# A change to a kernel

A Trainium2 kernel in raw Bass. Each change is traced through the code before it is run; then its result is given, and at the end why.

## The inputs

From the reference program:

~~~python
kernel_name = 'mk_flamingo_gated_d2_seqx_r4_6a84ba'
~~~

The reference program's inputs, by name, type and shape:

~~~text
x: float32 [16, 128, 256]
ctx_1024: float32 [16, 128, 256]
mask_BxSxS2_ff1: float32 [16, 128, 128]
g_xattn: float32 [2]
g_ffn: float32 [2]
L0_xattn_igate_w: float32 [8, 768]
L0_xattn_igate_b: float32 [8]
L0_xattn_fgate_w: float32 [8, 768]
L0_xattn_fgate_b: float32 [8]
L0_xattn_ln_scale: float32 [256]
L0_ffn_router_w: float32 [8, 256]
L0_ffn_expert_bias: float32 [8]
L0_ffn_w1: float32 [8, 512, 256]
L0_ffn_w3: float32 [8, 512, 256]
L0_ffn_w2: float32 [8, 256, 512]
L0_ffn_sw1: float32 [2, 512, 256]
L0_ffn_sw3: float32 [2, 512, 256]
L0_ffn_sw2: float32 [2, 256, 512]
L1_xattn_Wq: float32 [256, 256]
L1_xattn_bq: float32 [256]
L1_xattn_Wk: float32 [256, 256]
L1_xattn_bk: float32 [256]
L1_xattn_Wv: float32 [256, 256]
L1_xattn_bv: float32 [256]
L1_ffn_router_w: float32 [16, 256]
L1_ffn_correction_bias: float32 [16]
L1_ffn_gate_w: float32 [16, 256, 64]
L1_ffn_up_w: float32 [16, 256, 64]
L1_ffn_down_w: float32 [16, 64, 256]
L1_ffn_shared_gate_w: float32 [512, 256]
L1_ffn_shared_up_w: float32 [512, 256]
L1_ffn_shared_down_w: float32 [256, 512]
~~~

## The kernel

This version passes the check below. Parts that the changes do not touch are left out, as marked.

~~~python
from contextlib import ExitStack
import math
import numpy as np
import concourse.bass as bass
from concourse import mybir
F32 = mybir.dt.float32
F32R = mybir.dt.float32r
U32 = mybir.dt.uint32
I32 = mybir.dt.int32
ALU = mybir.AluOpType
ACT = mybir.ActivationFunctionType
AX = mybir.AxisListType
ds = bass.ds
B, S, D = 16, 128, 256
KT = D // 128
T = B * S
CH = 4
NCH = B // CH
NH0, DH0 = 8, 32
NH1, DH1 = 16, 16
HID = 512
HT = HID // 128
E0, NSH0 = 8, 2
# ... lines 24 to 30 left out
CELL_EPS = 1e-6
ROOT0 = math.sqrt(DH0)
BIG = 1e30
# ... lines 34 to 40 stand in the diff
for _name, _n in (("ID", 128), ("PEN", 128), ("BD0", 4), ("PAR", 2), ("REV", 16), ("EPS", 1), ("LNR", 1), ("ONE", 1),
                  ("TRI", 128), ("ONES", 128), ("KEEP", 128), ("STEP", B), ("TILE", NT)):
    C[_name] = _cols
    _cols += _n
C_ID, C_PEN, C_BD0, C_PAR, C_REV, C_EPS, C_LNR, C_ONE, C_TRI, C_ONES, C_KEEP, C_STEP, C_TILE = C.values()
C_END = _cols
def front(nc, X, XNT, ctxT_all, val, cst, small, loads, wg, bg, xn, AT, ET, m_dram, v_loaded, expo0, mrow1, m_first):
    half = CH // 2
    with ExitStack() as ctx:
        sb = lambda n, s, d=F32: ctx.enter_context(nc.sbuf_tensor("g_" + n, s, d))
        numbers = []
        def sem(n):
            handle = ctx.enter_context(nc.semaphore("g_" + n))
            numbers.append(handle.num)
            return handle
        pb = lambda n: ctx.enter_context(nc.psum_tensor("g_" + n, [128, 512], F32))
# ... lines 57 to 64 left out
        turned = [[pb(f"tp{p}{k}") for k in range(KT)] for p in range(2)]
        gate_ps, tok_ps, row_ps, back_ps = pb("gate_ps"), pb("tok_ps"), pb("row_ps"), pb("back_ps")
        x_loaded, ctx_loaded = [sem(f"x_loaded{c}") for c in range(NCH)], sem("ctx_loaded")
        cst_loaded, w_loaded, small_loaded = sem("cst_loaded"), sem("w_loaded"), sem("small_loaded")
# ... lines 69 to 77 left out
        block = ctx.enter_context(nc.Block())
        @block.sync
        def _(sp):
            x, ctxT, ctx_dram, consts = loads
            part = lambda c: slice(c * CH, (c + 1) * CH)
            tokens = lambda c: slice(c * 512, (c + 1) * 512)
# ... lines 84 to 87 left out
            sp.dma_start(wg_sb[:], wg).then_inc(w_loaded, 16)
            sp.dma_start(bg_sb[:], bg).then_inc(w_loaded, 16)
            for c in range(NCH):
                sp.dma_start(ctxT_all[:, :, tokens(c)], ctxT[:, :, tokens(c)]).then_inc(ctx_loaded, 16)
            for dst, src in small:
                sp.dma_start(dst, src).then_inc(small_loaded, 16)
# ... lines 94 to 103 left out
        def _(pool):
            pool.wait_ge(w_loaded, 32)
# ... lines 106 to 248 left out
def cell(nc, X, XNT, ctxT_all, val, v_loaded, m_dram, cst, AT, ET, g_in, g_tanh, lns, ln_tanh, tiles, h, hmv, hstd,
# ... lines 250 to 252 left out
    PIECES = 8
    EARLY = 5
    with ExitStack() as ctx:
        sb = lambda n, s, d=F32: ctx.enter_context(nc.sbuf_tensor("c_" + n, s, d))
        sem = lambda n: ctx.enter_context(nc.semaphore("c_" + n))
        two = lambda f, n, *a: [f(f"{n}{p}", *a) for p in range(2)]
        one_col = sb("one_col", [128, KT, DH0])
        oT = two(sb, "oT", [128, KT + 1, 128])
# ... lines 261 to 263 left out
        score = ctx.enter_context(nc.psum_tensor("c_score", [128, 4 * 512], F32))
# ... lines 265 to 271 left out
        block = ctx.enter_context(nc.Block())
        def wait(eng, counter, value):
            if value > 0:
                eng.wait_ge(counter, value)
# ... lines 276 to 329 left out
        def _(pe):
# ... lines 331 to 341 left out
            def values(i):
                pe.wait_ge(cmat_ready, i + 1)
                for q in range(2):
                    s = 2 * i + q
                    if i == 0:
                        pe.wait_ge(v_loaded, 16)
                        pe.wait_ge(ones_ready, 1)
                    wait(pe, oT_ready, s - 1)
                    for k in range(KT):
                        for r in range(4):
                            n = 4 * k + r
                            pe.matmul(pvT[q][32 * r:32 * r + 32, k * 128:(k + 1) * 128], val[:, s, n * DH0:(n + 1) * DH0],
                                      cmat[i % 2][:, q, k, r], start=True, stop=True, skip_group_check=True)
                    for x in range(2):
                        for r in range(4):
                            n = 2 * r + x
                            last = pe.matmul(pvT[q][32 * r:32 * r + 32, KT * 128:(KT + 1) * 128], one_col[:, x],
                                             cmat[i % 2][:, q, n // 4, n % 4], start=(x == 0), stop=(x == 1),
                                             skip_group_check=True)
                    last.then_inc(pv_ready, 1)
            def turn_back(i):
                wait(pe, h_ready, i)
                for q in range(2):
                    pe.wait_ge(oT_ready, 2 * i + q + 1)
                    for k in range(KT + 1):
                        at = q * D + k * 128 if k < KT else 512 + q * 128
# ... lines 368 to 377 left out
        def _(act):
            act.activation(g_tanh[:], g_in[:], ACT.Tanh).then_inc(tanh_ready, 1)
            def keep_out(i):
                for q in range(2):
                    act.wait_ge(pv_ready, 2 * i + q + 1)
                    wait(act, back_ready, i)
                    act.copy(oT[q][:].rearrange("p k t -> p (k t)"), pvT[q][:, 0:(KT + 1) * 128]).then_inc(oT_ready, 1)
            for i in range(PAIRS):
                wait_expo(act, i)
                wait(act, cmat_ready, i - 1)
                for q in range(2):
                    for k in range(KT):
                        for r in range(4):
                            at = (2 * i + q) * NH0 + 4 * k + r
# ... lines 392 to 455 left out
def attention_tiles(nc):
    t = {}
    with ExitStack() as ctx:
        def sb(n, s, d=F32, on=ctx):
            t[n] = on.enter_context(nc.sbuf_tensor("a_" + n, s, d))
# ... lines 461 to 465 left out
        for n, shape in (("bq4", [128, KT]), ("bkm", [128, 2, KT]), ("bvt", [128, D]), ("nmx0", [128, 4, 4]), ("nmx1", [128, 4, 4]),
                         ("rs", [128, NH1]), ("stats2", [128, B, 6]), ("mean_var2", [128, B, 2]), ("std2", [128, B]),
                         ("rstd2", [128, B]), ("shift2", [128, B])):
# ... lines 469 to 478 left out
        sb("rw_raw", [128, KT * E1])
        sb("rw", [128, 2, KT, E1], F32R)
# ... lines 481 to 484 left out
        sb("eb", [128, E1])
# ... lines 486 to 490 left out
            sb(n, [128, CH, G1])
        sb("largest", [128, CH, 8])
# ... lines 493 to 515 stand in the diff
    U = NB1 * HT
    NU = NCH * U
    PREP0 = B - CH - 1
    with ExitStack() as ctx:
        sem = lambda n: sems.enter_context(nc.semaphore("a_" + n))
        pb = lambda n, k=1: ctx.enter_context(nc.psum_tensor("a_" + n, [128, 512 * k], F32))
        two = lambda f, n, *a: [f(f"{n}{p}", *a) for p in range(2)]
        pair = lambda n: [t[n + "0"], t[n + "1"]]
        XNT, hi, lo, w, bqk, bq4, bkm, bv, bvt, rs, picked = (
            t[n] for n in ("XNT", "hi", "lo", "w", "bqk", "bq4", "bkm", "bv", "bvt", "rs", "picked"))
        stats2, mean_var2, std2, rstd2, shift2 = (t[n] for n in ("stats2", "mean_var2", "std2", "rstd2", "shift2"))
        rw_raw, rw, stats, mean_var, std, rstd, shift, eb = (
# ... lines 528 to 534 left out
        prT, oT, xn = [t[f"prT{g}"] for g in range(4)], t["oT"], t["xn"]
        raw, cb, hhi, hlo = pair("raw"), pair("cb"), pair("hhi"), pair("hlo")
# ... lines 537 to 543 left out
        turned = two(pb, "turned")
# ... lines 545 to 552 left out
        gate = [score[:, 1024 * q:1024 * q + 512] for q in range(2)]
        up = [score[:, 1024 * q + 512:1024 * q + 1024] for q in range(2)]
        y_bank = [turned[0], turned[1], out_ps]
        raw_loaded, rw_loaded, split_done = two(sem, "raw_loaded"), sem("rw_loaded"), sem("split_done")
# ... lines 557 to 559 left out
        xn_turned, hi_ready, lo_ready = sem("xn_turned"), sem("hi_ready"), sem("lo_ready")
        logits_ready, sum_ready, sig_ready = sem("logits_ready"), sem("sum_ready"), sem("sig_ready")
        comb_ready, comb_turned, comb_kept, comb_stored = (sem("comb_ready"), sem("comb_turned"), sem("comb_kept"),
                                                           sem("comb_stored"))
        cb_loaded, cb_used = two(sem, "cb_loaded"), two(sem, "cb_used")
        gu_ready, gu_free, silu_ready = sem("gu_ready"), sem("gu_free"), sem("silu_ready")
        hid_ready, hhi_ready, hlo_ready = sem("hid_ready"), sem("hhi_ready"), sem("hlo_ready")
        h_used, y_free, stored = sem("h_used"), sem("y_free"), sem("stored")
# ... lines 568 to 580 left out
        nth = {part: n + 1 for n, part in enumerate(parts)}
# ... lines 582 to 594 left out
        def wait_bank(eng, part):
            at = lambda part_: bank_nth.get(part_, 7)
# ... lines 597 to 603 left out
        def wait(eng, counter, value):
            if value > 0:
                eng.wait_ge(counter, value)
# ... lines 607 to 615 left out
        def _(sp):
            for p in range(2):
                sp.wait_ge(y_stored[p], 16 * ((NT + 1 - p) // 2))
# ... lines 619 to 623 left out
            sp.dma_start(rw_raw[:], rw_dram.rearrange("p k e -> p (k e)")).then_inc(rw_loaded, 16)
            sp.dma_start(eb[:], eb_dram.rearrange("(o n) -> o n", o=1).broadcast_to([128, E1])).then_inc(rw_loaded, 16)
            sp.dma_start(raw[0][:], w1_dram[0]).then_inc(raw_loaded[0], 16)
            for c in range(2, NCH):
                p = c % 2
                sp.wait_ge(proj_ready, nth[(c - 2, "v", 1)])
# ... lines 630 to 757 left out
            def values(s, g):
                c, j = s // CH, s % CH
                if g == 0:
                    wait_kept(pe, (c, "v", j // 2))
                    wait(pe, o_ready, s)
                wait_prT(pe, s, g)
                for i in range(4):
                    head = 8 * (i // 2) + 2 * g + i % 2
                    last = pe.matmul(out_ps[32 * i:32 * i + 32, g * 128:(g + 1) * 128], v1[c % 2][:, j, head],
                                     prT[g][:, i], start=True, stop=True, skip_group_check=True)
                last.then_inc(pv_ready, 1)
# ... lines 769 to 1051 left out
        def _(dve):
# ... lines 1053 to 1236 left out
            def last_block_lo(third):
                dve.wait_ge(block_hi, 1 if third == 0 else 2)
                cols = slice(third * WN // 3, (third + 1) * WN // 3)
                dve.tensor_tensor(blocks[2][1][:, cols], raw[1][:, cols], blocks[2][0][:, cols].bitcast(F32), ALU.subtract
                                  ).then_inc(block_lo, 1)
            def hidden(u):
                c, n = u // U, u % U
                b, ht, q = n // HT, n % HT, u % 2
                if b == 0:
                    dve.wait_ge(silu_ready, u + 1)
                    dve.tensor_tensor(hid[q], act_g[q], up[q], ALU.mult).then_inc(gu_free, 1)
                else:
# ... lines 1249 to 1255 left out
                    dve.wait_ge(silu_ready, u + 1)
                    dve.tensor_tensor(hid[q], hid[q], act_g[q], ALU.mult).then_inc(gu_free, 1)
                dve.drain().then_inc(hid_ready, 1)
                dve.wait_ge(hhi_ready, u + 1)
                dve.tensor_tensor(hlo[q][:], hid[q], hhi[q][:].bitcast(F32), ALU.subtract).then_inc(hlo_ready, 1)
            def add_chunk(c):
                dve.wait_ge(h_used, (c + 1) * U)
                for j in range(CH):
# ... lines 1264 to 1266 left out
                    if j % 2 == 1:
                        last.then_inc(y_free, 1)
# ... lines 1269 to 1352 left out
def top1(dve, src, oh, mx, rev, shape):
# ... lines 1354 to 1359 left out
    dve.drain()
    dve.tensor_reduce(mx, oh, AX.X, ALU.max)
# ... lines 1362 to 1368 stand in the diff
    HALF = CH // 2
    LATE = (2, 3)
    with ExitStack() as ctx:
        sb = lambda n, s, d=F32: ctx.enter_context(nc.sbuf_tensor("f_" + n, s, d))
# ... lines 1373 to 1386 stand in the diff
        N = B * E0
        lg, oh0, oh1, l2 = (raw1[:, N * n:N * (n + 1)].rearrange("p (s b e) -> p s b e", s=B, b=1) for n in range(4))
        chosen, total, running, pos, over = (raw1[:, N * n:N * (n + 1)].rearrange("p (e s) -> p e s", e=E0) for n in range(4, 9))
        lgT = raw1[0:NCH * E0, WN - 512:WN]
        ended = raw1[0:1, N * 9:N * 9 + NT * E0].rearrange("p (i e) -> p i e", i=NT)
# ... lines 1392 to 1395 left out
        gate, up = two(pb, "gate"), two(pb, "up")
        y_bank = [pb(f"y{n}") for n in range(3)]
        choice = pb("choice")
        turned = [choice, y_bank[2]]
# ... lines 1400 to 1403 left out
        hi_ready, lo_ready = sem("hi_ready"), sem("lo_ready")
        logits_ready, logits_kept, logits_turned, logits_taken = (sem("logits_ready"), sem("logits_kept"), sem("logits_turned"),
# ... lines 1406 to 1408 left out
        choice_done = sem("choice_done")
        slots_ready, weights_ready = sem("slots_ready"), sem("weights_ready")
        scattered, scattered2 = two(sem, "scattered"), two(sem, "scattered2")
# ... lines 1412 to 1418 stand in the diff
        gate_cols = lambda k, ht: slice(k * HID + ht * 128, k * HID + (ht + 1) * 128)
        up_cols = lambda k, ht: slice((KT + k) * HID + ht * 128, (KT + k) * HID + (ht + 1) * 128)
        down_cols = lambda ht: slice(2 * KT * HID + ht * D, 2 * KT * HID + (ht + 1) * D)
# ... lines 1422 to 1441 stand in the diff
                pool.wait_ge(hn_ready, LATE.index(c) + 1)
                for s in range(c * CH, (c + 1) * CH):
                    last = pool.tensor_tensor(X[:, s, :], X[:, s, :], h[:, s, :], ALU.add)
                last.then_inc(added, 1)
            def homes(k, part):
                at = slice(part * B // 2, (part + 1) * B // 2)
                pool.tensor_copy(XN[:, at, D:D + 1].bitcast(I32), home[:, k, at].rearrange("p (s o) -> p s o", o=1))
                pool.tensor_copy(XN[:, at, D + 1:D + 2], slot_weight[:, at, k:k + 1])
            def scatter(k, s, done):
                pool.indirect_dma_start(xg_dram, bass.IndirectOffsetOnAxis(ap=slots[:, k, s:s + 1], axis=0),
                                        XN[:, s, :], None).then_inc(done, 16)
# ... lines 1453 to 1458 left out
            pool.wait_ge(slots_blank, 16)
# ... lines 1460 to 1471 left out
        def _(pe):
            def turn(c, half):
                pe.wait_ge(xn_dve, c + 1)
                pe.wait_ge(xn_act, c + 1)
                wait(pe, lo_ready, 2 * c)
                for k in range(KT):
                    for j in range(HALF):
                        at = k * 256 + j * 128
                        last = pe.transpose(turned[half][:, at:at + 128], XN[:, c * CH + half * HALF + j, k * 128:(k + 1) * 128],
                                            cst[:, C_ID:C_ID + 128])
# ... lines 1482 to 1492 stand in the diff
                pe.wait_ge(logits_kept, 1)
                for j in range(CH):
                    last = pe.transpose(choice[:, j * NCH * E0:(j + 1) * NCH * E0], lgT[:, j * 128:(j + 1) * 128],
                                        cst[0:NCH * E0, C_ID:C_ID + NCH * E0])
# ... lines 1497 to 1504 left out
            def gate_up(u):
                c, n = u // U, u % U
                b, ht, q = n // HT, n % HT, u % 2
                wait(pe, gu_free, u - 1)
                if n == 0:
                    pe.wait_ge(lo_ready, 2 * c + 2)
# ... lines 1511 to 1522 stand in the diff
                b, ht, q = n // HT, n % HT, u % 2
                whi, wlo = shared[b]
                for part, h_, ready in ((0, hhi, hhi_ready), (1, hlo, hlo_ready)):
                    pe.wait_ge(ready, u + 1)
                    for j in range(CH):
                        use = 2 * c + j // 2
                        if n == 0 and part == 0 and j % 2 == 0:
                            if use == 2:
                                pe.wait_ge(lo_ready, 2 * NCH)
                            wait(pe, y_free, use - 2)
# ... lines 1533 to 1537 left out
                last.then_inc(h_used, 1)
# ... lines 1539 to 1555 left out
        def _(act):
# ... lines 1557 to 1565 left out
            def normalise(c):
                act.wait_ge(shift_ready, c + 1)
                for s in range(c * CH + HALF, (c + 1) * CH):
                    last = act.activation(XN[:, s, 0:D], X[:, s, :], ACT.Identity, bias=shift[:, s:s + 1],
                                          scale=rstd[:, s:s + 1])
# ... lines 1571 to 1581 stand in the diff
                act.copy(hhi[u % 2][:], hid_of(u)).then_inc(hhi_ready, 1)
            def block1_hi(half):
# ... lines 1584 to 1589 stand in the diff
            normalise(0)
            keep_hi(0, 0)
            keep_hi(0, 1)
            block1_hi(1)
            deviation(1, 2)
# ... lines 1595 to 1600 stand in the diff
                    deviation(2, 4)
                elif u == 12:
                    act.wait_ge(diff_ready, 1)
# ... lines 1604 to 1611 left out
        def _(dve):
# ... lines 1613 to 1626 left out
            def normalise(c):
# ... lines 1628 to 1633 left out
                for s in range(c * CH, c * CH + HALF):
                    last = dve.scalar_tensor_tensor(XN[:, s, 0:D], X[:, s, :], mean_var[:, s, 0:1],
                                                    rstd[:, s:s + 1].broadcast_to([128, D]), ALU.subtract, ALU.mult)
# ... lines 1637 to 1645 stand in the diff
            flat = lambda a: a[:].rearrange("p s b e -> p (s b e)")
            cols = lambda a: a[:].rearrange("p e s -> p (e s)")
            def block1_lo(third):
                dve.wait_ge(block_hi, 1 if third == 0 else 2)
                cols = slice(third * WN // 3, (third + 1) * WN // 3)
                dve.tensor_tensor(shared[1][1][:, cols], raw1[:, cols], shared[1][0][:, cols].bitcast(F32), ALU.subtract
                                  ).then_inc(block_lo, 1)
            def logits():
                dve.wait_ge(logits_ready, 1)
                dve.tensor_scalar(lgT[:], choice[0:NCH * E0, :], eb[0:NCH * E0], None, ALU.add).then_inc(logits_kept, 1)
# ... lines 1656 to 1714 left out
            def experts_of_tiles():
# ... lines 1716 to 1723 left out
                dve.tensor_copy(tile_expert[:], expert_c[:]).then_inc(choice_done, 1)
# ... lines 1725 to 1731 left out
                dve.drain()
                dve.tensor_tensor(slot_weight[:, :, 1:2], slot_weight[:, :, 0:1], e2[:], ALU.mult).then_inc(weights_ready, 1)
# ... lines 1734 to 1740 stand in the diff
                dve.wait_ge(hhi_ready, u + 1)
                dve.scalar_tensor_tensor(hlo[q][:], hid_of(u), 1.0, hhi[q][:].bitcast(F32), ALU.mult, ALU.subtract).then_inc(hlo_ready, 1)
            def add_half(c, half):
                dve.wait_ge(h_used, (c + 1) * U)
                for j in range(half * HALF, (half + 1) * HALF):
                    last = dve.scalar_tensor_tensor(X[:, c * CH + j, :],
# ... lines 1747 to 1752 stand in the diff
            statistics(0)
            normalise(0)
# ... lines 1755 to 1758 left out
            for u in range(NU):
# ... lines 1760 to 1799 left out
                    positions()
                elif u == 13:
# ... lines 1802 to 1816 stand in the diff
        pb = lambda n: ctx.enter_context(nc.psum_tensor("t_" + n, [128, 512], F32))
# ... lines 1818 to 1833 stand in the diff
            if not isinstance(value, int) or value > 0:
                eng.wait_ge(counter, value)
        def over(eng, body):
            body(0, 0, 1)
            body(1, 1, 2 - 1)
            pairs = (NT - 5) // 2
# ... lines 1840 to 1844 left out
        inside = lambda i, n: not isinstance(i, int) or i < n
        @block.sync
        def _(sp):
            def load(i, p, nth):
                wait(sp, xt_ready, i - 1)
                wait(sp, dest_ready, i - 1)
                sp.dma_start(x[p][:], xg_dram[ds(i * 128, 128), :]).then_inc(x_loaded[p], 16)
                if isinstance(i, int) and i == NT - 1:
                    for dst, src, loaded in later:
                        sp.dma_start(dst, src).then_inc(loaded, 16)
            sp.wait_ge(h_used, LAST_FIRST_BLOCK)
            over(sp, load)
        @block.gpsimd
        def _(pool):
            def send(i, p, nth):
                pool.wait_ge(y_ready, i + 1)
                pool.sem_inc(sent, 1)
                pool.indirect_dma_start(y_dram, bass.IndirectOffsetOnAxis(ap=dest[p][:, 0:1].bitcast(U32), axis=0), y[p][:],
                                        None).then_inc(y_stored[p], 16)
            over(pool, send)
        @block.tensor
        def _(pe):
            def turn_x(i, p, nth):
                pe.wait_ge(x_loaded[p], nth * 16)
                wait(pe, xT_ready, i)
                for k in range(KT):
# ... lines 1871 to 1885 stand in the diff
                for h in range(HT):
                    last = pe.transpose(h_turned[:, h * 128:(h + 1) * 128], hid[p][:, h * 128:(h + 1) * 128],
                                        cst[:, C_ID:C_ID + 128])
                last.then_inc(ht_ready, 1)
            def down(i, p, e):
                if isinstance(i, int) and i == 0:
                    pe.wait_ge(y_free, 2 * NCH)
                pe.wait_ge(hidT_ready, i + 1)
                wait(pe, y_ready, i - 1)
                for h in range(HT):
                    at = 2 * KT * HID + h * D
                    last = pe.matmul(y_ps[p][:, 0:D], hidT[p][:, h], W[:, ds(e, 1), at:at + D],
                                     start=(h == 0), stop=(h == HT - 1))
                last.then_inc(down_ready, 1)
            expert = lambda i: pe.value_load(tile_expert[0:1, ds(i, 1)], min_val=0, max_val=E0 - 1)
            def body(i, p, nth):
# ... lines 1902 to 1938 stand in the diff
                dve.wait_ge(up_ready, i + 1)
                wait(dve, ht_ready, i - 1)
                dve.tensor_tensor(hid[p][:], act_g[p][:], up[p][:], ALU.mult).then_inc(hid_ready, 1)
                wait(dve, y_stored[p], (nth - 1) * 16)
# ... lines 1943 to 1950 left out
            dve.wait_ge(h_used, NSH0 * HT * NCH)
# ... lines 1952 to 1955 left out
def program(nc, x, ctx_in, ctxT, mask, consts, token_homes, blank_rows, g_xattn, g_ffn, wg, bg, ln_scale, rw0, eb0, w0,
            wqkv, bqk, bv, rw1, eb1, w1, out):
    m_dram = nc.dram_tensor("m_rows", (128, 128), F32, kind="Internal").ap()
    xg_dram = nc.dram_tensor("slot_tokens", (NT * 128, D + 2), F32, kind="Internal").ap()
    y_dram = nc.dram_tensor("outputs", (2 * T + NT * 128, D), F32, kind="Internal").ap()
    comb_dram = nc.dram_tensor("comb_rows", (NCH * E1 * CH, 128), F32, kind="Internal").ap()
    with ExitStack() as ctx:
        sb = lambda n, s, d=F32: ctx.enter_context(nc.sbuf_tensor(n, s, d))
        X = sb("X", [128, B, D])
        cst = sb("cst", [128, C_END])
        g_in = sb("g_in", [128, 4])
        g_tanh = sb("g_tanh", [128, 4])
        slots_blank, v_loaded = ctx.enter_context(nc.semaphore("p_slots_blank")), ctx.enter_context(nc.semaphore("p_v_loaded"))
        t = attention_tiles(nc)
        y_stored, k_loaded, m_loaded = ([ctx.enter_context(nc.semaphore(f"p_{n}{p}")) for p in range(2)]
                                        for n in ("y_stored", "k_loaded", "m_loaded"))
        w_loaded, ones_ready = (ctx.enter_context(nc.semaphore(n)) for n in ("p_w_loaded", "p_ones_ready"))
        later = [(t["w"][:], wqkv.rearrange("w p k n -> p w k n"), w_loaded), (t["bqk"][:], bqk, w_loaded),
# ... lines 1974 to 1977 left out
        with ExitStack() as ctx1:
            sb1 = lambda n, s, d=F32: ctx1.enter_context(nc.sbuf_tensor(n, s, d))
            W = sb1("W", [128, E0, WN])
            slots, slot_weight = sb1("slots", [128, 2, B], U32), sb1("slot_weight", [128, B, 2])
            tile_expert = sb1("tile_expert", [1, NT], I32)
# ... lines 1983 to 1989 stand in the diff
            raw = W[:, E0 - 1, :]
            with ExitStack() as ctx2:
# ... lines 1992 to 2001 stand in the diff
                    XNT, AT, ET = sb0("XNT0", [128, KT, T]), sb0("AT", [128, 128]), sb0("ET", [128, 128])
                    ctxT_all, val = sb0("ctxT_all", [128, KT, T]), sb0("val", [128, B, D])
                    row = lambda a, n: a.rearrange("(o n) -> o n", o=1).broadcast_to([128, n])
                    small = [(g_in[:, 0:2], row(g_xattn, 2)), (g_in[:, 2:4], row(g_ffn, 2)), (lns[:], row(ln_scale, D)),
                             (home[:], token_homes), (eb[:], eb0), (rw_raw[:], rw0.rearrange("p k e -> p (k e)"))]
                    dead = front(nc, X, XNT, ctxT_all, val, cst, small, (x, ctxT, ctx_in, consts), wg, bg, h, AT[:], ET[:],
                                 m_dram, v_loaded, cell_tiles[1][0], cell_tiles[0][1], m_first)
                    cell(nc, X, XNT, ctxT_all, val, v_loaded, m_dram, cst, AT, ET, g_in, g_tanh, lns, ln_tanh, cell_tiles,
# ... lines 2010 to 2028 stand in the diff
    c = np.zeros((128, C_END), np.float32)
    p = np.arange(128)
# ... lines 2031 to 2048 left out
def kernel(**inputs):
# ... lines 2050 to 2062 left out
    w0 = [ffn_block(a["L0_ffn_sw1"][i].T, a["L0_ffn_sw3"][i].T, a["L0_ffn_sw2"][i].T) for i in range(NSH0)]
# ... lines 2064 to 2071 left out
    bqk = _np.stack([a["L1_xattn_" + n].reshape(KT, 128).T for n in ("bq", "bk")], axis=1)
# ... lines 2073 to 2094 left out
~~~

## The check

Each version is built for the chip and then run in the instruction-level simulator with its race detector on. The run must end, and the outputs must be finite and agree with the reference within bounds. A version can fail by a data race, a semaphore race, a deadlock, NaN or inf, wrong values, a read of memory that it has not written, or a refusal by the build. The simulator fills memory that was never written with NaN and refuses most reads of bytes that still belong to an earlier tile. The race detector takes semaphore waits and drains, with what follows from them, as order. Queue order serves between TensorE's matmuls and transposes, except in the row-tile case below; on another engine it does not order a compute instruction's write after an earlier compute instruction's read, whatever the distance. It also counts as data races, when nothing orders them, two engines on one PSUM bank and 32-partition quadrant, reads included; two matmuls from different row tiles of one tiling mode into one bank and quadrant; and two Pool instructions in which different Q7 cores both read or both write the same 16 partitions, the cores being counted from each operand's start partition. A wait on an engine's compute instruction covers its earlier compute instructions. Most reads of SBUF or PSUM bytes last written under another tensor's name are refused, padding included.

## Change 1, to the kernel above

~~~diff
--- before.py
+++ after.py
@@ -34,7 +34,8 @@
 WN = 6 * HID
 RW = (2 * NCH - 1) * E0
 DOWN_COLS = 4 * HID
-LATE_COLS = 3 * HID
+LATE_COLS = WN - HID
+BELOW_MIDDLE = 8456
 LAST_FIRST_BLOCK = NSH0 * HT * NCH - HT
 NT = 2 * T // 128 + E0 - 1
 _cols, C = 0, {}
@@ -493,23 +494,27 @@
         sb("one", [128, CH, 1])
         sb("one2", [128, CH, 1])
         with ExitStack() as room:
-            for n, shape in (("kbd1", [128, KT, 2, CH, 128]), ("qT0", [128, KT, CH, 128]), ("qT1", [128, KT, CH, 128]),
-                             ("kbd0", [128, KT, 2, CH, 128]), ("keyT1", [128, KT, CH, 128]), ("keyT0", [128, KT, CH, 128]),
-                             ("v10", [128, CH, NH1, 32]), ("v11", [128, CH, NH1, 32]), ("sc0", [128, 4, 4, 128]),
-                             ("sc1", [128, 4, 4, 128]), ("pen0", [128, CH, 128]), ("pen1", [128, CH, 128]),
-                             ("pr0", [128, 4, 4, 128]), ("pr1", [128, 4, 4, 128]), ("w", [128, 3, KT, D]), ("prT3", [128, 4, 128]),
-                             ("oT", [128, 4, 128]), ("o_sb0", [128, D]), ("o_sb1", [128, D]), ("bv", [128, D]), ("bqk", [128, 2, KT])):
+            for n, shape in (("kbd1", [128, KT, 2, CH, 128]), ("qT1", [128, KT, CH, 128]), ("qT0", [128, KT, CH, 128]),
+                             ("kbd0", [128, KT, 2, CH, 128]), ("sc0", [128, 4, 4, 128]), ("sc1", [128, 4, 4, 128]),
+                             ("pr0", [128, 4, 4, 128]), ("pr1", [128, 4, 4, 128]), ("prT3", [128, 4, 128]),
+                             ("oT", [128, 4, 128]), ("o_sb0", [128, D]), ("o_sb1", [128, D]),
+                             ("keyT1", [128, KT, CH, 128]), ("keyT0", [128, KT, CH, 128]),
+                             ("v10", [128, CH, NH1, 32]), ("v11", [128, CH, NH1, 32]), ("pen0", [128, CH, 128]),
+                             ("pen1", [128, CH, 128]), ("w", [128, 3, KT, D]), ("bv", [128, D]), ("bqk", [128, 2, KT])):
                 sb(n, shape, F32, room)
         for n in ("hhi0", "hhi1", "hlo0", "hlo1"):
             sb(n, [128, 512], F32R)
-        for n in ("act_g0", "act_g1", "hid0", "hid1"):
+        for n in ("act_g0", "act_g1"):
             sb(n, [128, 512])
         sb("raw1", [128, WN])
+        sb("block2hi", [128, WN], F32R)
+        sb("block2lo", [128, WN], F32R)
+        sb("between", [128, 2048 + 4 * 512 + 512])
         sb("xn", [128, CH, D])
         sb("cb0", [128, HT, 512])
         sb("cb1", [128, HT, 512])
-        sb("block2hi", [128, WN], F32R)
-        sb("block2lo", [128, WN], F32R)
+        for n in ("hid0", "hid1"):
+            sb(n, [128, 512])
     return t
 def attention_feed_forward(nc, block, sems, X, t, ctxT_dram, mask_dram, cst, tanh_col, rw_dram, eb_dram, w1_dram, comb_dram, out, tanh1_col,
                            y_dram, y_stored, w_loaded, k_loaded, m_loaded, ones_ready):
@@ -1362,7 +1367,7 @@
     dve.drain()
     dve.tensor_tensor(oh, oh, bc(mx), ALU.is_equal)
     dve.drain()
-def shared_feed_forward(nc, block, sems, X, XN, plain, W, w_dram, under_tokens, raw1, raw1_loaded, shared, rw, eb, h, hstd, cst, home, slots_blank,
+def shared_feed_forward(nc, block, sems, X, XN, plain, W, W_hi, w_dram, under_tokens, raw1, raw1_loaded, shared, rw, eb, h, hstd, cst, home, slots_blank,
                         xg_dram, slots, slot_weight, tile_expert, tanh_col):
     U = NSH0 * HT
     NU = NCH * U
@@ -1373,14 +1378,12 @@
         sem = lambda n: sems.enter_context(nc.semaphore("f_" + n))
         pb = lambda n: ctx.enter_context(nc.psum_tensor("f_" + n, [128, 512], F32))
         two = lambda f, n, *a: [f(f"{n}{p}", *a) for p in range(2)]
-        with nc.sbuf_tensor("f_plain2", [128, 3 * 512], F32) as plain2:
-            pass
-        xhi, xlo = sb("xhi", [128, KT, T], F32R), sb("xlo", [128, KT, T], F32R)
+        x_halves = sb("x_halves", [128, NCH, 2, KT, 512], F32R)
         hhi, hlo = two(sb, "hhi", [128, 512], F32R), two(sb, "hlo", [128, 512], F32R)
         hid1 = sb("hid1", [128, 512])[:]
-        plain2 = [plain2[:, 512 * n:512 * (n + 1)] for n in range(3)]
-        act_of = lambda u: (plain2 if u >= NU - U else plain)[u % 2]
-        hid_of = lambda u: hid1 if u % 2 else (plain2 if u >= NU - U else plain)[2]
+        hid_of = lambda u: hid1 if u % 2 else plain[u >= NU - U]
+        SPLIT = {16: 3, 17: 4, 18: 5, 25: 6, 26: 7, 28: 2, 29: 0, 30: 1}
+        nth_split = {e: n + 1 for n, e in enumerate(SPLIT.values())}
         hrstd = sb("hrstd", [128, B])
         stats, mean_var = sb("stats", [128, B, 6]), sb("mean_var", [128, B, 2])
         std, rstd, shift = (sb(n, [128, B]) for n in ("std", "rstd", "shift"))
@@ -1412,7 +1415,8 @@
         gu_ready, gu_free, silu_ready = sem("gu_ready"), sem("gu_free"), sem("silu_ready")
         hid_ready, hhi_ready, hlo_ready = sem("hid_ready"), sem("hhi_ready"), sem("hlo_ready")
         h_used, y_free = sem("h_used"), sem("y_free")
-        w_loaded = sem("w_loaded")
+        w_loaded, late_loaded = [sem(f"w_loaded{e}") for e in range(E0)], sem("late_loaded")
+        whi_ready, wlo_ready = sem("whi_ready"), sem("wlo_ready")
         def wait(eng, counter, value):
             if value > 0:
                 eng.wait_ge(counter, value)
@@ -1422,20 +1426,20 @@
         @block.sync
         def _(sp):
             for e in range(under_tokens, 5):
-                sp.dma_start(W[:, e, :], w_dram[NSH0 + e]).then_inc(w_loaded, 16)
+                sp.dma_start(W[:, e, :], w_dram[NSH0 + e]).then_inc(w_loaded[e], 16)
             sp.wait_ge(added, 2)
             sp.wait_ge(s2_done, 2)
             for e in (5, 6):
-                sp.dma_start(W[:, e, :], w_dram[NSH0 + e]).then_inc(w_loaded, 16)
+                sp.dma_start(W[:, e, :], w_dram[NSH0 + e]).then_inc(w_loaded[e], 16)
             sp.wait_ge(choice_done, 1)
-            sp.dma_start(W[:, 7, :], w_dram[NSH0 + 7]).then_inc(w_loaded, 16)
+            sp.dma_start(W[:, 7, :], w_dram[NSH0 + 7]).then_inc(w_loaded[7], 16)
             for p in range(2):
                 sp.wait_ge(scattered[p], 16 * B // 2)
                 sp.wait_ge(scattered2[p], 16 * B // 2)
-            sp.dma_start(W[:, 0, :], w_dram[NSH0]).then_inc(w_loaded, 16)
-            sp.dma_start(W[:, 1, 0:LATE_COLS], w_dram[NSH0 + 1, :, 0:LATE_COLS]).then_inc(w_loaded, 16)
+            sp.dma_start(W[:, 0, :], w_dram[NSH0]).then_inc(w_loaded[0], 16)
+            sp.dma_start(W[:, 1, 0:LATE_COLS], w_dram[NSH0 + 1, :, 0:LATE_COLS]).then_inc(w_loaded[1], 16)
             sp.wait_ge(hlo_ready, NU - U)
-            sp.dma_start(W[:, 1, LATE_COLS:WN], w_dram[NSH0 + 1, :, LATE_COLS:WN]).then_inc(w_loaded, 16)
+            sp.dma_start(W[:, 1, LATE_COLS:WN], w_dram[NSH0 + 1, :, LATE_COLS:WN]).then_inc(late_loaded, 16)
         @block.gpsimd
         def _(pool):
             def add(c):
@@ -1482,11 +1486,11 @@
                 last.then_inc(xn_turned, 1)
             def router():
                 pe.wait_ge(lo_ready, 2 * NCH)
-                passes = [(w_, x_, k) for k in range(KT) for w_, x_ in ((0, xhi), (0, xlo), (1, xhi))]
+                passes = [(w_, x_, k) for k in range(KT) for w_, x_ in ((0, 0), (0, 1), (1, 0))]
                 for m, (w_, x_, k) in enumerate(passes):
                     for c in range(NCH):
                         last = pe.matmul(choice[0:NCH * E0, :], rw[:, w_, k, (NCH - 1 - c) * E0:(2 * NCH - 1 - c) * E0],
-                                         x_[:, k, c * 512:(c + 1) * 512], start=(m == 0 and c == 0),
+                                         x_halves[:, c, x_, k], start=(m == 0 and c == 0),
                                          stop=(m == len(passes) - 1 and c == NCH - 1))
                 last.then_inc(logits_ready, 1)
             def turn_logits():
@@ -1511,12 +1515,12 @@
                 if u == HT:
                     pe.wait_ge(block_lo, 3)
                 whi, wlo = shared[b]
-                tokens = slice(c * 512, (c + 1) * 512)
+                xhi, xlo = (x_halves[:, c, half] for half in range(2))
                 for dst, cols in ((gate, gate_cols), (up, up_cols)):
                     for k in range(KT):
-                        pe.matmul(dst[q][:], whi[:, cols(k, ht)], xhi[:, k, tokens], start=(k == 0), stop=False)
-                        pe.matmul(dst[q][:], whi[:, cols(k, ht)], xlo[:, k, tokens], start=False, stop=False)
-                        last = pe.matmul(dst[q][:], wlo[:, cols(k, ht)], xhi[:, k, tokens], start=False, stop=(k == KT - 1))
+                        pe.matmul(dst[q][:], whi[:, cols(k, ht)], xhi[:, k], start=(k == 0), stop=False)
+                        pe.matmul(dst[q][:], whi[:, cols(k, ht)], xlo[:, k], start=False, stop=False)
+                        last = pe.matmul(dst[q][:], wlo[:, cols(k, ht)], xhi[:, k], start=False, stop=(k == KT - 1))
                 last.then_inc(gu_ready, 1)
             def down(u):
                 c, n = u // U, u % U
@@ -1571,11 +1575,10 @@
                 last.then_inc(xn_act, 1)
             def keep_hi(c, half):
                 act.wait_ge(xn_turned, 2 * c + half + 1)
-                at = c * 512 + half * 256
-                act.copy(xhi[:, :, at:at + 256], turned[half][:].rearrange("p (k t) -> p k t", k=KT)).then_inc(hi_ready, 1)
+                act.copy(x_halves[:, c, 0, :, half * 256:(half + 1) * 256], turned[half][:].rearrange("p (k t) -> p k t", k=KT)).then_inc(hi_ready, 1)
             def silu(u):
                 act.wait_ge(gu_ready, u + 1)
-                act.activation(act_of(u), gate[u % 2][:], ACT.Silu).then_inc(silu_ready, 1)
+                act.activation(hid_of(u), gate[u % 2][:], ACT.Silu).then_inc(silu_ready, 1)
             def keep_hhi(u):
                 act.wait_ge(hid_ready, u + 1)
                 wait(act, h_used, u - 1)
@@ -1584,6 +1587,14 @@
                 act.wait_ge(raw1_loaded, 16)
                 cols = slice(half * WN // 2, (half + 1) * WN // 2)
                 act.copy(shared[1][0][:, cols], raw1[:, cols]).then_inc(block_hi, 1)
+            def split_hi(u):
+                e = SPLIT[u]
+                act.wait_ge(w_loaded[e], 16)
+                if e < 3:
+                    act.wait_ge(h_used, LAST_FIRST_BLOCK)
+                elif e == 3:
+                    act.wait_ge(logits_ready, 1)
+                act.copy(W_hi[:, e], W[:, e, 0:KT * HID]).then_inc(whi_ready, 1)
             unscale(LATE[0])
             block1_hi(0)
             deviation(0, 1)
@@ -1595,6 +1606,8 @@
             for u in range(NU):
                 silu(u)
                 keep_hhi(u)
+                if u in SPLIT:
+                    split_hi(u)
                 if u == 0:
                     unscale(LATE[1])
                 elif u == 3:
@@ -1637,9 +1650,9 @@
                 last.then_inc(xn_dve, 1)
             def keep_lo(c, half):
                 dve.wait_ge(hi_ready, 2 * c + half + 1)
-                at = c * 512 + half * 256
-                dve.tensor_tensor(xlo[:, :, at:at + 256], turned[half][:].rearrange("p (k t) -> p k t", k=KT),
-                                  xhi[:, :, at:at + 256].bitcast(F32), ALU.subtract).then_inc(lo_ready, 1)
+                at = slice(half * 256, (half + 1) * 256)
+                dve.tensor_tensor(x_halves[:, c, 1, :, at], turned[half][:].rearrange("p (k t) -> p k t", k=KT),
+                                  x_halves[:, c, 0, :, at].bitcast(F32), ALU.subtract).then_inc(lo_ready, 1)
             shape = [128, B, 1, E0]
             rev = cst[:, C_REV:C_REV + E0].rearrange("p (a b e) -> p a b e", a=1, b=1).broadcast_to(shape)
             spread = lambda a: a[:].rearrange("p g (k o) -> p g k o", o=1).broadcast_to(shape)
@@ -1734,7 +1747,7 @@
             def hidden(u):
                 q = u % 2
                 dve.wait_ge(silu_ready, u + 1)
-                dve.tensor_tensor(hid_of(u), act_of(u), up[q][:], ALU.mult).then_inc(gu_free, 1)
+                dve.tensor_tensor(hid_of(u), hid_of(u), up[q][:], ALU.mult).then_inc(gu_free, 1)
                 dve.drain().then_inc(hid_ready, 1)
             def low(u):
                 q = u % 2
@@ -1747,6 +1760,11 @@
                                                     y_bank[(2 * c + half) % 3][:, (j % 2) * D:(j % 2 + 1) * D],
                                                     tanh_col, X[:, c * CH + j, :], ALU.mult, ALU.add)
                 last.then_inc(y_free, 1)
+            def split_lo(u):
+                e = SPLIT[u]
+                dve.wait_ge(whi_ready, nth_split[e])
+                gates = W[:, e, 0:KT * HID]
+                dve.tensor_tensor(gates.bitcast(F32R), gates, W_hi[:, e].bitcast(F32), ALU.subtract).then_inc(wlo_ready, 1)
             dve.reciprocal(hrstd[:], hstd[:])
             dve.drain().then_inc(hrstd_ready, 1)
             add_h(0)
@@ -1802,15 +1820,17 @@
                     slot_weights()
                 elif u == 14:
                     experts_of_tiles()
+                elif u in SPLIT:
+                    split_lo(u)
         def add_last(dve):
             for j in range(CH):
                 last = dve.scalar_tensor_tensor(X[:, (NCH - 1) * CH + j, :],
                                                 y_bank[(2 * NCH - 2 + j // 2) % 3][:, (j % 2) * D:(j % 2 + 1) * D],
                                                 tanh_col, X[:, (NCH - 1) * CH + j, :], ALU.mult, ALU.add)
             last.then_inc(y_free, 2)
-        return add_last, w_loaded, choice_done, h_used, y_free
-def routed_tiles(nc, block, sems, W, xg_dram, y_dram, tile_expert, cst, y_stored, later, before):
-    add_last, w_loaded, choice_done, h_used, y_free = before
+        return add_last, late_loaded, wlo_ready, choice_done, h_used, y_free
+def routed_tiles(nc, block, sems, W, W_hi, xg_dram, y_dram, tile_expert, cst, y_stored, later, before):
+    add_last, late_loaded, wlo_ready, choice_done, h_used, y_free = before
     with ExitStack() as ctx:
         sb = lambda n, s, d=F32: ctx.enter_context(nc.sbuf_tensor("t_" + n, s, d))
         sem = lambda n: sems.enter_context(nc.semaphore("t_" + n))
@@ -1818,16 +1838,19 @@
         two = lambda f, n, *a: [f(f"{n}{p}", *a) for p in range(2)]
         x = two(sb, "x", [128, D + 2])
         next_dest, dest = two(sb, "next_dest", [128, 2], I32), two(sb, "dest", [128, 2], I32)
+        y = two(sb, "y", [128, D])
         xT = two(sb, "xT", [128, KT, 128])
-        y = two(sb, "y", [128, D])
+        xT_hi, xT_lo = two(sb, "xT_hi", [128, KT, 128], F32R), two(sb, "xT_lo", [128, KT, 128], F32R)
+        hidT = two(sb, "hidT", [128, HT, 128])
+        sb("under", [128, BELOW_MIDDLE])
         act_g = two(sb, "act_g", [128, HID])
         hid = two(sb, "hid", [128, HID])
-        hidT = two(sb, "hidT", [128, HT, 128])
         gate, up, y_ps = two(pb, "gate"), two(pb, "up"), two(pb, "y_ps")
         x_turned, h_turned = pb("x_turned"), pb("h_turned")
         x_loaded = two(sem, "x_loaded")
         xt_ready, xT_ready, gate_ready, up_ready = sem("xt_ready"), sem("xT_ready"), sem("gate_ready"), sem("up_ready")
         silu_ready, hid_ready, ht_ready, hidT_ready = sem("silu_ready"), sem("hid_ready"), sem("ht_ready"), sem("hidT_ready")
+        xhi_ready = sem("xhi_ready")
         down_ready, y_ready = sem("down_ready"), sem("y_ready")
         dest_ready, sent = sem("dest_ready"), sem("sent")
         def wait(eng, counter, value):
@@ -1871,15 +1894,21 @@
                     last = pe.transpose(x_turned[:, k * 128:(k + 1) * 128], x[p][:, k * 128:(k + 1) * 128],
                                         cst[:, C_ID:C_ID + 128])
                 last.then_inc(xt_ready, 1)
-            def product(i, p, out, part, ready, e):
-                if part == 0:
-                    pe.wait_ge(xT_ready, i + 1)
+            def gates(i, p, e):
+                pe.wait_ge(xT_ready, i + 1)
                 wait(pe, hid_ready, i - 1)
                 for k in range(KT):
-                    at = (part * KT + k) * HID
-                    last = pe.matmul(out[p][:], xT[p][:, k], W[:, ds(e, 1), at:at + HID],
-                                     start=(k == 0), stop=(k == KT - 1))
-                last.then_inc(ready, 1)
+                    cols = slice(k * HID, (k + 1) * HID)
+                    pe.matmul(gate[p][:], xT_hi[p][:, k], W_hi[:, ds(e, 1), cols], start=(k == 0), stop=False)
+                    pe.matmul(gate[p][:], xT_hi[p][:, k], W[:, ds(e, 1), cols].bitcast(F32R), start=False, stop=False)
+                    last = pe.matmul(gate[p][:], xT_lo[p][:, k], W_hi[:, ds(e, 1), cols], start=False, stop=(k == KT - 1))
+                last.then_inc(gate_ready, 1)
+            def ups(i, p, e):
+                wait(pe, hid_ready, i - 1)
+                for k in range(KT):
+                    at = (KT + k) * HID
+                    last = pe.matmul(up[p][:], xT[p][:, k], W[:, ds(e, 1), at:at + HID], start=(k == 0), stop=(k == KT - 1))
+                last.then_inc(up_ready, 1)
             def turn_hidden(i, p):
                 pe.wait_ge(hid_ready, i + 1)
                 wait(pe, hidT_ready, i)
@@ -1902,37 +1931,48 @@
                 e = expert(i)
                 if inside(i, NT - 1):
                     e_next = expert(i + 1)
-                    product(i + 1, 1 - p, gate, 0, gate_ready, e_next)
+                    gates(i + 1, 1 - p, e_next)
+                if inside(i, NT - 2):
+                    turn_x(i + 2, p, nth + 1)
                 turn_hidden(i, p)
                 if inside(i, NT - 1):
-                    product(i + 1, 1 - p, up, 1, up_ready, e_next)
-                if inside(i, NT - 2):
-                    turn_x(i + 2, p, nth + 1)
+                    ups(i + 1, 1 - p, e_next)
                 down(i, p, e)
             turn_x(0, 0, 1)
             pe.wait_ge(choice_done, 1)
-            pe.wait_ge(w_loaded, 16 * (E0 + 1))
+            pe.wait_ge(late_loaded, 16)
+            pe.wait_ge(wlo_ready, E0)
             e0 = expert(0)
-            product(0, 0, gate, 0, gate_ready, e0)
-            product(0, 0, up, 1, up_ready, e0)
+            gates(0, 0, e0)
             turn_x(1, 1, 1)
+            ups(0, 0, e0)
             over(pe, body)
         @block.scalar
         def _(act):
+            def keep_xhi(i, p):
+                act.wait_ge(xt_ready, i + 1)
+                act.copy(xT_hi[p][:].rearrange("p k t -> p (k t)"), x_turned[:, 0:D]).then_inc(xhi_ready, 1)
             def body(i, p, nth):
                 act.wait_ge(gate_ready, i + 1)
                 wait(act, hid_ready, i - 1)
                 act.activation(act_g[p][:], gate[p][:], ACT.Silu).then_inc(silu_ready, 1)
+                if inside(i, NT - 2):
+                    keep_xhi(i + 2, p)
                 act.wait_ge(ht_ready, i + 1)
                 wait(act, down_ready, i - 1)
                 act.copy(hidT[p][:].rearrange("p h t -> p (h t)"), h_turned[:]).then_inc(hidT_ready, 1)
+            keep_xhi(0, 0)
+            keep_xhi(1, 1)
             over(act, body)
         @block.vector
         def _(dve):
             def keep_x(i, p):
                 dve.wait_ge(xt_ready, i + 1)
                 wait(dve, up_ready, i - 1)
-                dve.tensor_copy(xT[p][:].rearrange("p k t -> p (k t)"), x_turned[:, 0:D]).then_inc(xT_ready, 1)
+                dve.tensor_copy(xT[p][:].rearrange("p k t -> p (k t)"), x_turned[:, 0:D])
+                dve.wait_ge(xhi_ready, i + 1)
+                dve.tensor_tensor(xT_lo[p][:].rearrange("p k t -> p (k t)"), x_turned[:, 0:D],
+                                  xT_hi[p][:].rearrange("p k t -> p (k t)").bitcast(F32), ALU.subtract).then_inc(xT_ready, 1)
                 dve.tensor_copy(next_dest[p][:], x[p][:, D:D + 2].bitcast(I32)).then_inc(dest_ready, 1)
             def body(i, p, nth):
                 dve.wait_ge(silu_ready, i + 1)
@@ -1983,7 +2023,7 @@
             room = W[:].rearrange("p e n -> p (e n)")
             under_tokens = 2
             XN = room[:, 0:B * (D + 2)].rearrange("p (s d) -> p s d", s=B)
-            plain = [W[:, 1, LATE_COLS + 512 * n:LATE_COLS + 512 * (n + 1)] for n in range(3)]
+            plain = W[:, 1, LATE_COLS:WN]
             cell_tiles = [[room[:, 4096 * n + 2048 * p:4096 * n + 2048 * (p + 1)]
                            .rearrange("p (q k r t) -> p q k r t", q=2, k=KT, r=4) for p in range(2)] for n in range(4)]
             h = room[:, 16384:16384 + B * D].rearrange("p (s d) -> p s d", s=B)
@@ -1992,10 +2032,15 @@
                 sb2 = lambda n, s, d=F32: ctx2.enter_context(nc.sbuf_tensor(n, s, d))
                 home, hmv, eb = sb2("home", [128, 2, B], I32), sb2("hmv", [128, B, 2]), sb2("eb0", [128, 1])
                 hstd = sb2("hstd", [128, B])
+                rw = sb2("rw0_halves", [128, 2, KT, RW], F32R)
+                with ExitStack() as place:
+                    place.enter_context(nc.sbuf_tensor("under_whi", [128, WN + HID], F32))
+                    whi = place.enter_context(nc.sbuf_tensor("whi", [128, E0, KT * HID], F32R))
+                    plain2 = place.enter_context(nc.sbuf_tensor("plain2", [128, 512], F32))[:]
                 m_first, raw1_loaded = (ctx2.enter_context(nc.semaphore(n)) for n in ("p_m_first", "p_raw1_loaded"))
                 halves_of = lambda n: [sb2(n + half, [128, WN], F32R) for half in ("hi", "lo")]
                 sw0 = halves_of("sw0")
-                rw_raw, rw = room[:, 20480:20480 + KT * RW], sb2("rw0_halves", [128, 2, KT, RW], F32R)
+                rw_raw = room[:, 20480:20480 + KT * RW]
                 with ExitStack() as ctx0:
                     sb0 = lambda n, s, d=F32: ctx0.enter_context(nc.sbuf_tensor(n, s, d))
                     lns, ln_tanh = sb0("lns", [128, D]), sb0("ln_tanh", [128, D])
@@ -2010,19 +2055,19 @@
                          h, hmv, hstd, raw, w0[0], w0[1], sw0, rw_raw[:], rw, blank_rows, xg_dram, slots_blank, m_first,
                          raw1_loaded, dead)
                 block = ctx.enter_context(nc.Block(no_gpsimd_drain=True))
-                before = shared_feed_forward(nc, block, ctx, X, XN, plain, W, w0, under_tokens, raw, raw1_loaded,
+                before = shared_feed_forward(nc, block, ctx, X, XN, (plain, plain2), W, whi, w0, under_tokens, raw, raw1_loaded,
                                              [sw0, halves_of("sw1")], rw, eb, h, hstd, cst, home, slots_blank, xg_dram, slots,
                                              slot_weight, tile_expert, g_tanh[:, 2:3])
             @block.gpsimd
             def _(pool):
-                pool.wait_ge(before[3], NSH0 * HT * NCH)
+                pool.wait_ge(before[4], NSH0 * HT * NCH)
                 for p in range(2):
                     pool.memset(t[f"v1{p}"][:], 0.0)
                 pool.drain()
                 for p in range(2):
                     pool.memset(t[f"v1{p}"][:, :, :, DH1:DH1 + 1], 1.0)
                 pool.drain().then_inc(ones_ready, 1)
-            routed_tiles(nc, block, ctx, W, xg_dram, y_dram, tile_expert, cst, y_stored, later, before)
+            routed_tiles(nc, block, ctx, W, whi, xg_dram, y_dram, tile_expert, cst, y_stored, later, before)
         attention_feed_forward(nc, block, ctx, X, t, ctxT, mask, cst, g_tanh[:, 1:2], rw1, eb1, w1, comb_dram, out,
                                g_tanh[:, 3:4], y_dram, y_stored, w_loaded, k_loaded, m_loaded, ones_ready)
 def constants():
~~~

### Trace

1. Hunks in order.
- LATE_COLS goes from 1536 to 2560; BELOW_MIDDLE = 8456 is new.
- attention_tiles reorders its room tensors, moves block2hi/lo, hid0/1 and adds `between`.
- shared_feed_forward gains `W_hi`. `xhi`/`xlo` become `x_halves` [128, 4, 2, 2, 512]; `act_of` goes; `hid_of` uses hid1 or one of two 512-column pieces. SPLIT is new.
- `w_loaded` becomes one semaphore per expert plus `late_loaded`; `whi_ready` and `wlo_ready` are new.
- PE router, gate_up and ACT/DVE keep_hi/keep_lo use x_halves. silu writes `hid_of(u)` and hidden multiplies in place.
- ACT gains split_hi, DVE gains split_lo, and the return tuple grows.
- routed_tiles: gate product from three F32R passes, xT_hi/xT_lo, `xhi_ready`, a new PE order, new tile order with `under`.
- program: `plain` is one piece, `rw` moves before sw0, and `place` takes addresses for whi and plain2 and frees them.

2. Constants: WN = 3072, KT*HID = 1024, U = 8, NU = 32, NCH = 4, LAST_FIRST_BLOCK = 28, NT = 39.

3. LATE_COLS. XN covers 16*258 = 4128 words of room, so it ends in W[1] at column 1056. `plain` is columns 2560 to 3071. Does the late load meet it? It waits `hlo_ready, NU - U` = 24. The last even u using plain is 22, and low(22) is covered by 24. Its ACT reader keep_hhi(22) is covered through hhi_ready. Closed.

4. hid_of in place. silu(u) overwrites the buffer of u-2. Before it in the ACT queue stands keep_hhi(u-1), but low(u-2) on DVE must have read. gate_up(u) waits `gu_free, u - 1`, which is hidden(u-2); whether low(u-2) precedes hidden(u-1) rests on lines left out (1760 on). The old code also had hid_of(u) shared by u and u-2, but its writer was DVE itself. keep_hhi(u-1) waits `hid_ready, u`, after hidden(u-1)'s drain; if low(u-2) is issued before hidden(u-1), it is covered. The order of these calls is not shown; this stays open.

5. Address of whi. Inside ctx2: home 32 words, hmv 32, eb padded 8, hstd 16, rw 224, total 312. Then `place` takes under_whi (3072+512 = 3584), whi 8192, plain2 512, and closes, so those addresses are handed out again. Counting from offset 0 after rw, whi is 3584 to 11775 and whi[e] starts at 3584 + 1024e. plain2 is 11776 to 12287.
The routed tiles confirm the intent: x 2*264, dests 4*8, y 512, xT 512, hi/lo 1024, hidT 1024 give 3632. Adding 8456 gives 12088 = 312 + 11776, the end of whi. So act_g starts just past it.

6. What lies under whi during the shared phase? After `place`, `sw0 = halves_of("sw0")` takes 0 to 3071 (hi) and 3072 to 6143 (lo). ctx0 opens and closes. Then the call evaluates `[sw0, halves_of("sw1")]` before the body runs, so sw1hi takes 6144 to 9215 and sw1lo 9216 to 12287. Only then does `x_halves = sb(...)` take 12288 on.
- whi[0], whi[1]: 3584 to 5631, in sw0lo.
- whi[2]: 5632 to 6655, in sw0lo and 512 words of sw1hi.
- whi[3]: 6656 to 7679, in sw1hi columns 512 to 1535.
- whi[4]: 7680 to 8703, sw1hi columns 1536 to 2559.
- whi[5]: 8704 to 9727, sw1hi and sw1lo.
- whi[6], whi[7] and plain2: sw1lo.

7. Do the guards fit that map? split_hi waits for h_used 28 if e < 3, and for logits_ready if e == 3. These fit sw0 followed directly by x_halves: plain2 would end at x_halves word 6144, the end of chunk 2. But sw1 comes first in the printed allocation order. No printed wait protects sw1.

8. Run it. ACT at u=16: silu(16), keep_hhi(16), then split_hi(16) with e = 3. W[3] is loaded from the start (range(2, 5)), and logits_ready comes before the choice work at u=13-14. `act.copy(W_hi[:, 3], W[:, 3, 0:1024])` writes sw1hi columns 512 to 1535. Who reads those later? gate_up(20): c=2, n=4, b=1, ht=0. gate_cols(1, 0) is 512 to 639, all in whi[3]. The first matmul for k=1 takes `whi[:, cols(k, ht)]` from there.

9. Is this a race first? Earlier readers: silu(16) waited gu_ready 17, which covers gate_up(15), the last block-1 gate product of chunk 1. down reads columns 2048 on, outside whi[3]. At u=17, whi[4] reaches column 2559; keep_hhi(17) waits `h_used, 16`, which covers down(15). At u=18, whi[5] is covered likewise. Later readers: gate_up(20) waits `gu_free, 19`; hidden(18) waited silu_ready 19, and silu(18) stands behind split_hi(16) and split_hi(17). A wait on an ACT instruction covers its earlier ones, so the writes are ordered before that read. split_hi(18) stands after silu(18), so its write into sw1hi columns 2560 to 3071 and sw1lo columns 0 to 511 is covered neither by silu_ready 19 nor thus by gu_free 19. gate_up(20) reads wlo columns 0 to 127 and 512 to 639; columns 0 to 511 belong to whi[5].

10. That corrects part of step 9: whi[3] is ordered, whi[5] is not strictly ordered against gate_up(20)'s read of sw1lo, so a race is possible there. Yet in gate_up(20) the k=1 hi operand is certain to have been last written as whi. The check refuses such a read on every schedule.

11. Routed part, briefly. F32R operands: W's gate half is written by DVE as F32R via bitcast, and W_hi by ACT. xT_hi(i+2) overwrites slot p: xt_ready(i+2) comes after gates(i+1) in PE order, thus after gates(i). x_turned is refilled after xT_ready, whose DVE producer waited xhi_ready. PE order: turn_x(i+2) before turn_hidden(i); ACT keeps xhi after silu(i), and no cycle shows. split_lo for e=1 touches columns 0 to 1023 only, loaded under w_loaded[1]; the late half has late_loaded, which PE waits for. `before[4]` is h_used in the new tuple of six.

12. Weighing: the certain fault is whi[3] and whi[4] laid over sw1hi while block 1 still serves chunks 2 and 3. The forecast is that gate_up(20) is refused as a read of bytes last written under another tensor's name. A race report through whi[5], or wrong values, ranks behind it. The remaining doubt is an allocation order other than the stack order that the printed reuse implies.

Verdict before the run: it reads memory that it has not written, or goes out of bounds (chance of passing: 17 in 100).

### Result

The version failed with a data race.

~~~text
RaceCondition: Single-core race (core 0)
READ(sw1lo) without proper synchronization with prior op WRITE(whi) which is Activation instruction #241, but this READ is only synchronized with Activation instructions through #240.
Prior Instruction I-2561 : ACT TensorCopy wait:S[f_w_loaded5]>=16 out=[dt.float32r@whi_set+5120:[[8192, 128], [1, 1024]]] in=[dt.float32@W_set+15360:[[24576, 128], [1, 1024]]]  update:S[f_whi_ready]++1
Current Instruction I-2072 :  PE Matmult out=[dt.float32@f_gate0_set:[[512, 128], [1, 512]]] in=[dt.float32r@f_x_halves_set+4096:[[8192, 128], [1, 512]], dt.float32r@sw1lo_set:[[3072, 128], [1, 128]]] start_tensor_calc=False stop_tensor_calc=False tile_size=(128, 128) tile_position=(0, 0) 
~~~

## Trying a fix

Step 9 found it: I-2561 is `split_hi(18)` writing whi[5] at `whi+5120`, and I-2072 is a `gate_up(20)` matmul reading `sw1lo` columns 0 to 127. Allocating sw1 after `x_halves` clears whi's 11776 words and plain2, because step 7's guards fit that map.

~~~diff
--- before.py
+++ after.py
@@ -1380,4 +1380,5 @@
         two = lambda f, n, *a: [f(f"{n}{p}", *a) for p in range(2)]
         x_halves = sb("x_halves", [128, NCH, 2, KT, 512], F32R)
+        shared = [shared[0], [sb("sw1" + half, [128, WN], F32R) for half in ("hi", "lo")]]
         hhi, hlo = two(sb, "hhi", [128, 512], F32R), two(sb, "hlo", [128, 512], F32R)
         hid1 = sb("hid1", [128, 512])[:]
@@ -1970,6 +1971,6 @@
                 dve.wait_ge(xt_ready, i + 1)
                 wait(dve, up_ready, i - 1)
+                dve.wait_ge(xhi_ready, i + 1)
                 dve.tensor_copy(xT[p][:].rearrange("p k t -> p (k t)"), x_turned[:, 0:D])
-                dve.wait_ge(xhi_ready, i + 1)
                 dve.tensor_tensor(xT_lo[p][:].rearrange("p k t -> p (k t)"), x_turned[:, 0:D],
                                   xT_hi[p][:].rearrange("p k t -> p (k t)").bitcast(F32), ALU.subtract).then_inc(xT_ready, 1)
@@ -2057,5 +2058,5 @@
                 block = ctx.enter_context(nc.Block(no_gpsimd_drain=True))
                 before = shared_feed_forward(nc, block, ctx, X, XN, (plain, plain2), W, whi, w0, under_tokens, raw, raw1_loaded,
-                                             [sw0, halves_of("sw1")], rw, eb, h, hstd, cst, home, slots_blank, xg_dram, slots,
+                                             [sw0], rw, eb, h, hstd, cst, home, slots_blank, xg_dram, slots,
                                              slot_weight, tile_expert, g_tanh[:, 2:3])
             @block.gpsimd
~~~

whi and plain2 then cover only sw0 and chunks 0 to 2 of `x_halves`, dead at each split; the space total stays the same. A second fault is mended: in `keep_x` the DVE copy could read the bank of `x_turned` beside ACT's `keep_xhi`, so the `xhi_ready` wait now precedes it. No increment lies between, so no cycle arises. Left-out DVE branches and the later attention overlays remain the risk. Chance of passing: 80 in 100.

The patched version passed the check.

The run confirms that allocating sw1 behind `x_halves` cures the overlap; the patched version was not run on a chip. The change's split weights stay. No run tested the `keep_x` hunk alone; it gives up the overlap of DVE's plain copy with ACT's. "whi's 11776 words" is false: `whi` holds 8192, and 11776 is where it ends, counted past `rw`.

## Why change 1 failed

A semaphore wait for a count that a compute instruction raised orders that instruction and the compute instructions before it on that engine, none issued later. The rule comes from the check and the message. Before the change no `whi` existed: `sw1` had bytes of its own during the shared phase, so nothing wrote there after block 1 was split.

The second hazard has its own rule: two engines on one PSUM bank and 32-partition quadrant race, reads included. Before the change DVE alone copied `x_turned` out. With `keep_xhi`, ACT reads the same bank after the same `xt_ready`, so one of the two reads has to wait for the other; the patch makes DVE wait for `xhi_ready` before its first read. No run reported this pair.

A chip would be harmed by the code's own overlap: block 1 still serves chunks 2 and 3 from overwritten weights (not run).

The trace in hindsight. Steps 5 to 9 found the overlap and the very pair. Step 10 ranked it wrongly: "a race is possible there", with the refusal of the k=1 `whi` read held certain. It assumed that read is met first. The printed loop issues the `wlo` product of k=0 before any k=1 product, and sw1hi columns 0 to 127 are in `whi[2]`, not yet written. So `sw1lo` columns 0 to 127 come first. Missing order is also a fault for the detector whatever the timing, so "possible" undervalued it. Step 12 repeated the ranking.

Step 11 missed the hazard in `keep_x`: it looked at the refill of `x_turned`, not at its two readers. The PSUM page of the Trainium skill says that reads against reads collide on trn2.

The address sums of steps 5 and 6 recount correctly.

To carry over. When a tensor is placed over addresses freed for later tensors, work out the layout in the order in which Python evaluates the allocations, call arguments included. Then take the overlapping reads in issue order, and count a read and a write of the same bytes that nothing orders as a race, whatever the timing.
